# Reordering of the prologue's LayerNorm statistics, norms and splits across the engines, and of the last head pair's LoRA merge steps

A Trainium2 kernel in raw Bass, reviewed for correctness before it was run.

## The reference

~~~python
import numpy as np
import jax
import jax.numpy as jnp
def _softmax(x, axis=-1):
    return jax.nn.softmax(x, axis=axis)
def _gelu(x):
    return jax.nn.gelu(x, approximate=True)
def _silu(x):
    return jax.nn.silu(x)
def _sigmoid(x):
    return jax.nn.sigmoid(x)
def _layernorm(x, axis=-1, eps=1e-05):
    m = jnp.mean(x, axis=axis, keepdims=True)
    v = jnp.var(x, axis=axis, keepdims=True)
    return (x - m) / jnp.sqrt(v + eps)
def _scatter_add(tgt, idx, src, axis=0):
    return tgt.at[idx].add(src)
def _segment_sum(src, seg, n):
    return jax.ops.segment_sum(src, seg, n)
kernel_name = 'mk_flamingo_gated_d1_seqx_r8_53bad9'
def setup_inputs(seed: int=0):
    np.random.seed(seed)
    _w = jnp.asarray
    def _rec_inputs():
        import jax
        import jax.numpy as jnp
        _rk = jax.random.key(seed)
        x = 7.22e-05 + 1 * jax.random.normal(jax.random.fold_in(_rk, 1), (8, 128, 512), jnp.float32)
        _lenS = 128 - jax.random.randint(jax.random.fold_in(_rk, 7), (8,), 0, max(1, 128 // 4) + 1, jnp.int32)
        _lenS2 = 128 - jax.random.randint(jax.random.fold_in(_rk, 8), (8,), 0, max(1, 128 // 4) + 1, jnp.int32)
        _ctx_4096P = jax.random.normal(jax.random.fold_in(_rk, 11), (8, 16, 512), jnp.float32)
        _ctx_4096c = jax.random.dirichlet(jax.random.fold_in(_rk, 511), 0.3 * jnp.ones((16,), jnp.float32), (8, 128))
        _ctx_4096t = jnp.einsum('bsk,bkd->bsd', _ctx_4096c, _ctx_4096P)
        _ctx_4096t = _ctx_4096t * jax.lax.rsqrt(jnp.mean(jnp.square(_ctx_4096t)) + 1e-12) * 0.953939
        ctx_4096 = 4.13588e-05 + 0.999923 * (_ctx_4096t + 0.3 * jax.random.normal(jax.random.fold_in(_rk, 611), (8, 128, 512), jnp.float32))
        _validS = jnp.arange(128)[None, :] < _lenS[:, None]
        _validS2 = jnp.arange(128)[None, :] < _lenS2[:, None]
        _causal = jnp.tril(jnp.ones((128, 128), dtype=bool))
        mask_BxSxS2_bk0 = jnp.logical_not(jnp.broadcast_to(_validS2[:, None, :], (8, 128, 128)))
        _g = jax.random.normal(jax.random.fold_in(_rk, 9001), (2, 1), jnp.float32)
        _g = jnp.sign(_g) * jnp.maximum(jnp.abs(_g), 1.0) + (_g == 0) * 1.0
        g_xattn = _g[0]
        g_ffn = _g[1]
        return (x, ctx_4096, mask_BxSxS2_bk0, g_xattn, g_ffn)
    x, ctx_4096, mask_BxSxS2_bk0, g_xattn, g_ffn = _rec_inputs()
    def _L0_xattn_setup():
        import jax, jax.numpy as jnp
        import numpy as np
        B, LQ, LK, D, H, DH = (2, 128, 128, 512, 32, 128)
        EPS = 1e-05
        def _rmsnorm(x, weight):
            var = jnp.mean(jnp.square(x), axis=-1, keepdims=True)
            return x * jax.lax.rsqrt(var + EPS) * weight
        key = jax.random.key(seed)
        ks = jax.random.split(key, 8)
        scale = 0.02
        return {'hidden_states': jax.random.normal(ks[0], (B, LQ, D), jnp.float32), 'key_value_states': jax.random.normal(ks[1], (B, LK, D), jnp.float32), 'attention_mask': jax.random.randint(ks[2], (B, LQ, LK), 0, 2) > 0, 'position_bias': jax.random.normal(ks[3], (H, LQ, LK), jnp.float32), 'ln_weight': jnp.ones((D,), jnp.float32), 'w_q': jax.random.normal(ks[4], (H * DH, D), jnp.float32) * scale, 'w_k': jax.random.normal(ks[5], (H * DH, D), jnp.float32) * scale, 'w_v': jax.random.normal(ks[6], (H * DH, D), jnp.float32) * scale, 'w_out': jax.random.normal(ks[7], (D, H * DH), jnp.float32) * scale}
    _L0_xattn_all = _L0_xattn_setup()
    _L0_xattn_in = {k: v for k, v in _L0_xattn_all.items() if k in ('position_bias', 'ln_weight', 'w_q', 'w_k', 'w_v', 'w_out')}
    del _L0_xattn_all
    def _L0_ffn_setup():
        import jax, jax.numpy as jnp
        import numpy as np
        B_, S, D_IN, D_OUT = (4, 256, 512, 512)
        N, RANK, ALPHA = (8, 16, 32)
        SCALE = ALPHA / RANK
        key = jax.random.key(seed)
        kx, ka, kb, kw, kbias = jax.random.split(key, 5)
        x = jax.random.normal(kx, (B_, S, D_IN), dtype=jnp.float32)
        lora_A = jax.random.normal(ka, (N, RANK, D_IN), dtype=jnp.float32) * (1.0 / np.sqrt(D_IN))
        lora_B = jax.random.normal(kb, (N, D_OUT, RANK), dtype=jnp.float32) * (1.0 / np.sqrt(RANK))
        W = jax.random.normal(kw, (D_OUT, D_IN), dtype=jnp.float32) * (1.0 / np.sqrt(D_IN))
        bias = jax.random.normal(kbias, (D_OUT,), dtype=jnp.float32) * 0.01
        lora_weights = jnp.full((N,), 1.0 / N, dtype=jnp.float32)
        return {'x': x, 'lora_A': lora_A, 'lora_B': lora_B, 'W': W, 'bias': bias, 'lora_weights': lora_weights}
    _L0_ffn_all = _L0_ffn_setup()
    _L0_ffn_in = {k: v for k, v in _L0_ffn_all.items() if k in ('lora_A', 'lora_B', 'W', 'bias', 'lora_weights')}
    del _L0_ffn_all
    return {'x': x, 'ctx_4096': ctx_4096, 'mask_BxSxS2_bk0': mask_BxSxS2_bk0, 'g_xattn': g_xattn, 'g_ffn': g_ffn, 'L0_xattn_position_bias': _L0_xattn_in['position_bias'], 'L0_xattn_ln_weight': _L0_xattn_in['ln_weight'], 'L0_xattn_w_q': _L0_xattn_in['w_q'], 'L0_xattn_w_k': _L0_xattn_in['w_k'], 'L0_xattn_w_v': _L0_xattn_in['w_v'], 'L0_xattn_w_out': _L0_xattn_in['w_out'], 'L0_ffn_lora_A': _L0_ffn_in['lora_A'], 'L0_ffn_lora_B': _L0_ffn_in['lora_B'], 'L0_ffn_W': _L0_ffn_in['W'], 'L0_ffn_bias': _L0_ffn_in['bias'], 'L0_ffn_lora_weights': _L0_ffn_in['lora_weights']}
def reference(x, ctx_4096, mask_BxSxS2_bk0, g_xattn, g_ffn, L0_xattn_position_bias, L0_xattn_ln_weight, L0_xattn_w_q, L0_xattn_w_k, L0_xattn_w_v, L0_xattn_w_out, L0_ffn_lora_A, L0_ffn_lora_B, L0_ffn_W, L0_ffn_bias, L0_ffn_lora_weights):
    import jax
    import jax.numpy as jnp
    def _L0_xattn_ref(hidden_states, key_value_states, attention_mask, position_bias, ln_weight, w_q, w_k, w_v, w_out):
        import jax, jax.numpy as jnp
        import numpy as np
        B, LQ, LK, D, H, DH = (2, 128, 128, 512, 32, 128)
        EPS = 1e-05
        def _rmsnorm(x, weight):
            var = jnp.mean(jnp.square(x), axis=-1, keepdims=True)
            return x * jax.lax.rsqrt(var + EPS) * weight
        x = _rmsnorm(hidden_states, ln_weight)
        b, lq, _ = x.shape
        lk = key_value_states.shape[1]
        h_q = (x @ w_q.T).reshape(b, lq, H, DH)
        h_k = (key_value_states @ w_k.T).reshape(b, lk, H, DH)
        h_v = (key_value_states @ w_v.T).reshape(b, lk, H, DH)
        score = jnp.einsum('bqhd,bkhd->bhqk', h_q, h_k)
        score = score + position_bias[None]
        m = attention_mask[:, None]
        score = jnp.where(m, score, -jnp.inf)
        score = jax.nn.softmax(score, axis=-1)
        score = jnp.where(m, score, 0.0)
        attn = jnp.einsum('bhqk,bkhd->bqhd', score, h_v).reshape(b, lq, H * DH)
        out = attn @ w_out.T
        return hidden_states + out
    def _L0_ffn_ref(x, lora_A, lora_B, W, bias, lora_weights):
        import jax, jax.numpy as jnp
        import numpy as np
        B_, S, D_IN, D_OUT = (4, 256, 512, 512)
        N, RANK, ALPHA = (8, 16, 32)
        SCALE = ALPHA / RANK
        h = jnp.einsum('bsd,nrd->nbsr', x, lora_A)
        coef = (SCALE * lora_weights)[:, None, None]
        lora_out = jnp.einsum('nbsr,nor->bso', h, lora_B * coef)
        base = jnp.einsum('bsd,od->bso', x, W) + bias
        return base + lora_out
    x = x + jnp.tanh(g_xattn[0]) * _L0_xattn_ref(_layernorm(x, axis=-1), ctx_4096, mask_BxSxS2_bk0, L0_xattn_position_bias, L0_xattn_ln_weight, L0_xattn_w_q, L0_xattn_w_k, L0_xattn_w_v, L0_xattn_w_out)
    x = x + jnp.tanh(g_ffn[0]) * _L0_ffn_ref(_layernorm(x, axis=-1), L0_ffn_lora_A, L0_ffn_lora_B, L0_ffn_W, L0_ffn_bias, L0_ffn_lora_weights)
    return x
_drawn_inputs = setup_inputs
def setup_inputs(seed=0):
    import zlib
    import numpy as np
    out = dict(_drawn_inputs(seed))
    spreads = {'L0_xattn_ln_weight': (1.0, 0.554), 'L0_ffn_lora_weights': (0.125, 0.2)}
    factors = {'L0_ffn_bias': 8.0}
    for name, (base, spread) in spreads.items():
        noise = np.random.default_rng([zlib.crc32(name.encode()), seed]).standard_normal(out[name].shape)
        drawn = base * np.exp(spread * noise) if base else spread * noise
        out[name] = jnp.asarray(drawn.astype(out[name].dtype))
    for name, factor in factors.items():
        out[name] = (out[name] * factor).astype(out[name].dtype)
    return out
~~~

## The kernel before

This version passed the check below.

~~~python
import concourse.bass as bass
from concourse import mybir
from contextlib import ExitStack
FP32 = mybir.dt.float32
FP32R = mybir.dt.float32r
U8 = mybir.dt.uint8
ALU = mybir.AluOpType
ACT = mybir.ActivationFunctionType
AX = mybir.AxisListType
B, S, D = 8, 128, 512
H, DH = 32, 128
P = 128
NC = D // P
HB = B // 2
HT = HB * S
PAIRS = H // 2
N_LORA, RANK = 8, 16
EPS = 1e-5
LORA_SCALE = 2.0
MASKED = 1e30
def gated_block(nc, x, ctx_t, mask, g_xattn, g_ffn, bias, ln_w, wq, wk, wv, wo,
                lora_a, lora_bt, w_t, ffn_bias, lora_w, out):
    stack = ExitStack()
    with stack:
        def sb(name, shape, dt=FP32):
            return stack.enter_context(nc.sbuf_tensor(name, shape, dt))
        def ps(name):
            return stack.enter_context(nc.psum_tensor(name, [P, 512], FP32))
        def sem(name):
            return stack.enter_context(nc.semaphore(name))
        x_tok = sb("x_tok", [P, B, D])
        acc = sb("acc", [P, B, D])
        xn_hi = sb("xn_hi", [P, NC, B * S], FP32R)
        xn_lo = sb("xn_lo", [P, NC, B * S], FP32R)
        cx_hi = sb("cx_hi", [P, NC, B * S], FP32R)
        cx_lo = sb("cx_lo", [P, NC, B * S], FP32R)
        wqk_stage = sb("wqk_stage", [P, 2, 2, D])
        wqk_hi = sb("wqk_hi", [P, 2, 2, D], FP32R)
        wqk_lo = sb("wqk_lo", [P, 2, 2, D], FP32R)
        wv_stage = sb("wv_stage", [P, NC, 2 * DH])
        wv_hi = sb("wv_hi", [P, NC, 2 * DH], FP32R)
        wv_lo = sb("wv_lo", [P, NC, 2 * DH], FP32R)
        wo_stage = sb("wo_stage", [P, 2, D])
        wo_hi = sb("wo_hi", [P, 2, D], FP32R)
        wo_lo = sb("wo_lo", [P, 2, D], FP32R)
        q_t = sb("q_t", [P, HT])
        k_t = sb("k_t", [P, HT])
        v_tok = sb("v_tok", [P, 2, HB, 2 * DH])
        at_hi = sb("at_hi", [P, 2, HT], FP32R)
        at_lo = sb("at_lo", [P, 2, HT], FP32R)
        scores = sb("scores", [P, HB, S])
        prob = sb("prob", [P, HB, S])
        prob_t = sb("prob_t", [P, HT])
        bias_stage = sb("bias_stage", [P, 2, S])
        bias_mask = sb("bias_mask", [P, 2, HB, S])
        mask_u8 = sb("mask_u8", [P, B, S], U8)
        mask_add = sb("mask_add", [P, B, S])
        row_used = sb("row_used", [P, B])
        row_best = sb("row_best", [P, B])
        neg_max_t = sb("neg_max_t", [P, HB])
        row_sum = sb("row_sum", [P, HB])
        row_inv = sb("row_inv", [P, HB])
        ident = sb("ident", [P, P])
        neg_half = sb("neg_half", [P, 2, HB])
        ln_w_b = sb("ln_w_b", [P, D])
        ffn_bias_b = sb("ffn_bias_b", [P, D])
        bn = sb("bn", [P, B, 6])
        mean_var = sb("mean_var", [P, B, 2])
        norm_in = sb("norm_in", [P, 2, B])
        norm_out = sb("norm_out", [P, 2, B])
        norm_v = sb("norm_v", [P, 2, B])
        gate_in = sb("gate_in", [P, 2])
        gate = sb("gate", [P, 2])
        lora_w_col = sb("lora_w_col", [P, 1])
        lora_a_sb = sb("lora_a_sb", [P, D])
        lora_b_sb = sb("lora_b_sb", [P, D])
        wf_hi = sb("wf_hi", [P, NC, D], FP32R)
        wf_lo = sb("wf_lo", [P, NC, D], FP32R)
        wf = wqk_stage[:, :, :, :].rearrange("p a b n -> p (a b) n")
        ve, rms_in, rstd, rms = norm_in[:, 0, :], norm_in[:, 1, :], norm_out[:, 0, :], norm_out[:, 1, :]
        ve_inv, neg_mean = norm_v[:, 0, :], norm_v[:, 1, :]
        ps_s, ps_q, ps_k, ps_t, ps_pv, ps_z = (ps(n) for n in ("ps_s", "ps_q", "ps_k", "ps_t", "ps_pv", "ps_z"))
        ps_x = [ps("ps_x0"), ps("ps_x1")]
        ps_f = [ps_q, ps_k]
        x_in = [sem(f"x_in{t}") for t in range(B)]
        cx_first_in = [sem(f"cx_first_in{c}") for c in range(NC)]
        cx_second_in, first_k_in = sem("cx_second_in"), sem("first_k_in")
        wqk_in = [sem(f"wqk_in{j}") for j in range(2)]
        wv_in, wo_in, bias_in, mask_in = sem("wv_in"), sem("wo_in"), sem("bias_in"), sem("mask_in")
        gate_ld, ln_w_in, lora_in, wf_in = sem("gate_ld"), sem("ln_w_in"), sem("lora_in"), sem("wf_in")
        out_stored = sem("out_stored")
        cx_hi_done, cx_first_split, cx_second_split = sem("cx_hi_done"), sem("cx_first_split"), sem("cx_second_split")
        first_k_hi, first_k_split, first_v_rest = sem("first_k_hi"), sem("first_k_split"), sem("first_v_rest")
        wqk_hi_done = [sem(f"wqk_hi_done{j}") for j in range(2)]
        wqk_split = [sem(f"wqk_split{j}") for j in range(2)]
        wv_hi_done, wv_split, wo_hi_done, wo_split = (sem(n) for n in ("wv_hi_done", "wv_split", "wo_hi_done", "wo_split"))
        consts = sem("consts")
        norm_in_ready, norm_out_ready = sem("norm_in_ready"), sem("norm_out_ready")
        rstd_ready, y_done, xs_done = (sem(n) for n in ("rstd_ready", "y_done", "xs_done"))
        z_turned, z_hi_done, z_split = sem("z_turned"), sem("z_hi_done"), sem("z_split")
        pool_step, vec_step = sem("pool_step"), sem("vec_step")
        q_done, q_copied, k_done, k_copied = (sem(n) for n in ("q_done", "q_copied", "k_done", "k_copied"))
        s_done, bm_ready, s_biased, neg_max, exp_done, row_inv_done, row_scale, p_norm = (
            sem(n) for n in ("s_done", "bm_ready", "s_biased", "neg_max", "exp_done", "row_inv_done", "row_scale", "p_norm"))
        t_done, pt_copied, pv_done, at_hi_done, at_split = (sem(n) for n in ("t_done", "pt_copied", "pv_done", "at_hi_done", "at_split"))
        v_done, v_copied = sem("v_done"), sem("v_copied")
        o_done, o_added = sem("o_done"), sem("o_added")
        gate_ready, mask_ready, used_ready = sem("gate_ready"), sem("mask_ready"), sem("used_ready")
        lora_scaled, m_done, m_added, m_hi_done, m_split = (sem(n) for n in ("lora_scaled", "m_done", "m_added", "m_hi_done", "m_split"))
        x_gated = sem("x_gated")
        bias_gated, x2_done, z_normed, x2_biased, f_done, f_out = (
            sem(n) for n in ("bias_gated", "x2_done", "z_normed", "x2_biased", "f_done", "f_out"))
        block = stack.enter_context(nc.Block())
        def as_f32(ap):
            return ap.bitcast(FP32)
        ctx_stage = [v_tok[:, :, :, :].rearrange("p s b n -> p (s b n)").rearrange("p (c n) -> p c n", c=NC),
                     acc[:, HB:B, :]]
        xs = [lora_a_sb, lora_b_sb]
        def turned(n):
            return ps_z if n % 2 == 0 else ps_x[1] if n < B else ps_s
        def tokens(t):
            return slice(t * S, (t + 1) * S)
        def half(s):
            return slice(s * HT, (s + 1) * HT)
        @block.sync
        def _(sp):
            def load_wqk(p, j):
                sp.dma_start(wqk_stage[:, j, 0, :], wq[2 * p + j]).then_inc(wqk_in[j], 16)
                sp.dma_start(wqk_stage[:, j, 1, :], wk[2 * p + j]).then_inc(wqk_in[j], 16)
            sp.dma_start(ctx_stage[0][:, 0, :], ctx_t[0, :, 0, :]).then_inc(cx_first_in[0], 16)
            sp.dma_start(wqk_stage[:, 0, 1, :], wk[0]).then_inc(first_k_in, 16)
            for c in range(1, NC):
                sp.dma_start(ctx_stage[0][:, c, :], ctx_t[0, :, c, :]).then_inc(cx_first_in[c], 16)
            sp.dma_start(wv_stage[:, :, :], wv[0]).then_inc(wv_in, 16)
            for t in range(HB):
                sp.dma_start(x_tok[:, t, :], x[t]).then_inc(x_in[t], 16)
            load_wqk(0, 1)
            sp.dma_start(ln_w_b[:, :], ln_w.partition_broadcast(P)).then_inc(ln_w_in, 16)
            sp.dma_start(wqk_stage[:, 0, 0, :], wq[0]).then_inc(wqk_in[0], 16)
            for t in range(HB, B):
                sp.dma_start(x_tok[:, t, :], x[t]).then_inc(x_in[t], 16)
            sp.dma_start(mask_u8[:, :, :], mask).then_inc(mask_in, 16)
            sp.dma_start(bias_stage[:, :, :], bias[0]).then_inc(bias_in, 16)
            sp.dma_start(ctx_stage[1], ctx_t[1]).then_inc(cx_second_in, 16)
            sp.dma_start(wo_stage[:, :, :], wo[0]).then_inc(wo_in, 16)
            sp.dma_start(gate_in[:, 0:1], g_xattn.partition_broadcast(P)).then_inc(gate_ld, 16)
            sp.dma_start(gate_in[:, 1:2], g_ffn.partition_broadcast(P)).then_inc(gate_ld, 16)
            sp.dma_start(ffn_bias_b[:, :], ffn_bias.partition_broadcast(P)).then_inc(gate_ld, 16)
            def prefetch(p):
                sp.wait_ge(wv_split, p + 1)
                sp.dma_start(wv_stage[:, :, :], wv[p + 1]).then_inc(wv_in, 16)
                for j in range(2):
                    sp.wait_ge(wqk_split[j], p + 1)
                    load_wqk(p + 1, j)
                sp.wait_ge(wo_split, p + 1)
                sp.dma_start(wo_stage[:, :, :], wo[p + 1]).then_inc(wo_in, 16)
                sp.wait_ge(bm_ready, 4 * p + 4)
                sp.dma_start(bias_stage[:, :, :], bias[p + 1]).then_inc(bias_in, 16)
            sp.wait_ge(first_v_rest, 1)
            prefetch(0)
            sp.wait_ge(z_turned, B)
            sp.dma_start(lora_a_sb[:, :], lora_a).then_inc(lora_in, 16)
            sp.dma_start(lora_b_sb[:, :], lora_bt).then_inc(lora_in, 16)
            sp.dma_start(lora_w_col[:, :], lora_w).then_inc(lora_in, 16)
            with sp.Fori(1, PAIRS - 1) as p:
                prefetch(p)
            for j in range(2):
                sp.wait_ge(wqk_split[j], PAIRS)
            sp.dma_start(wf, w_t).then_inc(wf_in, 16)
            for t in range(B):
                sp.wait_ge(f_out, t + 1)
                sp.dma_start(out[t], acc[:, t, :]).then_inc(out_stored, 16)
            sp.wait_ge(out_stored, 16 * B)
        @block.gpsimd
        def _(pool):
            step = [0]
            def link(ins):
                step[0] += 1
                ins.then_inc(pool_step, 1)
                pool.wait_ge(pool_step, step[0])
            g = nc.gpsimd
            link(g.memset(ident[:, :], 0.0))
            link(g.affine_select(out=ident[:, :], in_=ident[:, :], compare_op=ALU.not_equal, fill=1.0,
                                 base=0, pattern=[[-1, P]], channel_multiplier=1))
            g.memset(neg_half[:, :, :], -0.5).then_inc(consts, 1)
            pool.wait_ge(consts, 1)
            def norm_scales(s):
                h = slice(s * HB, (s + 1) * HB)
                pool.wait_ge(norm_in_ready, s + 1)
                g.tensor_tensor(out=norm_out[:, :, h], in0=norm_in[:, :, h], in1=neg_half[:, :, :],
                                op=ALU.pow).then_inc(norm_out_ready, 1)
            def bias_and_mask(p, k):
                s, j = k // 2, k % 2
                if k == 0:
                    pool.wait_ge(bias_in, 16 * (p + 1))
                if not (isinstance(p, int) and 4 * p + k < 2):
                    pool.wait_ge(s_biased, 4 * p + k - 1)
                g.tensor_tensor(out=bias_mask[:, j, :, :],
                                in0=bias_stage[:, j, :].unsqueeze(1).to_broadcast([P, HB, S]),
                                in1=mask_add[:, s * HB:(s + 1) * HB, :], op=ALU.add).then_inc(bm_ready, 1)
            pool.wait_ge(wv_hi_done, 1)
            g.tensor_tensor(out=wv_lo[:, NC // 2:, :], in0=wv_stage[:, NC // 2:, :],
                            in1=as_f32(wv_hi[:, NC // 2:, :]), op=ALU.subtract).then_inc(first_v_rest, 1)
            norm_scales(0)
            norm_scales(1)
            pool.wait_ge(mask_in, 16)
            g.tensor_scalar(mask_add[:, :, :], mask_u8[:, :, :], MASKED, -MASKED, ALU.mult, ALU.add).then_inc(mask_ready, 1)
            pool.wait_ge(mask_ready, 1)
            bias_and_mask(0, 0)
            for c in range(NC):
                pool.wait_ge(cx_hi_done, NC + c + 1)
                g.tensor_tensor(out=cx_lo[:, c, half(1)], in0=ctx_stage[1][:, c, :],
                                in1=as_f32(cx_hi[:, c, half(1)]), op=ALU.subtract).then_inc(cx_second_split, 1)
            for k in range(1, 4):
                bias_and_mask(0, k)
            with pool.Fori(1, PAIRS - 1) as p:
                for k in range(4):
                    bias_and_mask(p, k)
            pool.wait_ge(lora_in, 48)
            g.tensor_scalar(lora_b_sb[:, :], lora_b_sb[:, :], lora_w_col[:, 0:1], LORA_SCALE,
                            ALU.mult, ALU.mult).then_inc(lora_scaled, 1)
            pool.wait_ge(gate_ready, 1)
            g.tensor_scalar(ffn_bias_b[:, :], ffn_bias_b[:, :], gate[:, 1:2], 1.0,
                            ALU.mult, ALU.mult).then_inc(bias_gated, 1)
            pool.wait_ge(bias_gated, 1)
            for k in range(4):
                bias_and_mask(PAIRS - 1, k)
            def x2_scale(t):
                pool.wait_ge(x2_done, t + 1)
                link(g.tensor_scalar(ve[:, t:t + 1], mean_var[:, t, 1:2], EPS, None, ALU.add))
                link(g.tensor_tensor(out=rstd[:, t:t + 1], in0=ve[:, t:t + 1], in1=neg_half[:, 0, 0:1], op=ALU.pow))
                g.tensor_scalar(neg_mean[:, t:t + 1], mean_var[:, t, 0:1], rstd[:, t:t + 1], -1.0,
                                ALU.mult, ALU.mult).then_inc(rstd_ready, 1)
            def x2_bias(t):
                pool.wait_ge(z_normed, t + 1)
                g.tensor_tensor(out=x_tok[:, t, :], in0=x_tok[:, t, :], in1=ffn_bias_b[:, :],
                                op=ALU.add).then_inc(x2_biased, 1)
            x2_scale(0)
            for t in range(1, B):
                x2_scale(t)
                x2_bias(t - 1)
            x2_bias(B - 1)
        @block.tensor
        def _(pe):
            def three(o, l_hi, l_lo, r_hi, r_lo, start, stop):
                nc.tensor.matmul(o, l_hi, r_hi, start=start, stop=False)
                nc.tensor.matmul(o, l_hi, r_lo, start=False, stop=False)
                return nc.tensor.matmul(o, l_lo, r_hi, start=False, stop=stop)
            def project(k, key, arriving=False):
                s, j = k // 2, k % 2
                o, r_hi, r_lo = (ps_k, cx_hi, cx_lo) if key else (ps_q, xn_hi, xn_lo)
                for c in range(NC):
                    if arriving:
                        pe.wait_ge(cx_first_split, c + 1)
                    w = slice(c * DH, (c + 1) * DH)
                    last = three(o[:, :], wqk_hi[:, j, int(key), w], wqk_lo[:, j, int(key), w],
                                 r_hi[:, c, half(s)], r_lo[:, c, half(s)], c == 0, c == NC - 1)
                last.then_inc(k_done if key else q_done, 1)
            def values(s):
                for i in range(2):
                    for b in (2 * i, 2 * i + 1):
                        o = ps_x[i][:, (b % 2) * 2 * DH:(b % 2 + 1) * 2 * DH]
                        for c in range(NC):
                            last = three(o, cx_hi[:, c, tokens(s * HB + b)], cx_lo[:, c, tokens(s * HB + b)],
                                         wv_hi[:, c, :], wv_lo[:, c, :], c == 0, c == NC - 1)
                    last.then_inc(v_done, 1)
            def turn(src, n, ready):
                pe.wait_ge(ready, n % B + 1)
                if n >= 2:
                    pe.wait_ge(z_split, n - 1)
                else:
                    pe.wait_ge(v_copied, 2)
                for c in range(NC):
                    last = nc.tensor.transpose(turned(n)[:, c * P:(c + 1) * P], src[:, c * P:(c + 1) * P], ident[:, :])
                last.then_inc(z_turned, 1)
            def out_tile(p, k, b):
                first = 8 * p - 4 + 2 * k
                if b == 0:
                    pe.wait_ge(wo_split, p + (k > 0))
                    pe.wait_ge(at_split, 4 * p + k)
                if b < 2 and k < 4:
                    pe.wait_ge(v_copied, 4 * p + k + 2)
                else:
                    pe.wait_ge(o_added, first + b - 1)
                for j in range(2):
                    last = three(ps_x[b % 2][:, :], at_hi[:, j, tokens(b)], at_lo[:, j, tokens(b)],
                                 wo_hi[:, j, :], wo_lo[:, j, :], j == 0, j == 1)
                last.then_inc(o_done, 1)
            def score(p, k):
                u = 4 * p + k
                pe.wait_ge(q_copied, u + 1)
                pe.wait_ge(k_copied, u + 1)
                if not (isinstance(u, int) and u == 0):
                    pe.wait_ge(s_biased, u)
                for b in range(HB):
                    last = nc.tensor.matmul(ps_s[:, tokens(b)], q_t[:, tokens(b)], k_t[:, tokens(b)], start=True, stop=True)
                last.then_inc(s_done, 1)
            def turn_probs(p, k):
                u = 4 * p + k
                pe.wait_ge(p_norm, u + 1)
                for b in range(HB):
                    last = nc.tensor.transpose(ps_t[:, tokens(b)], prob[:, b, :], ident[:, :])
                last.then_inc(t_done, 1)
            def attend(p, k):
                u, s, j = 4 * p + k, k // 2, k % 2
                pe.wait_ge(pt_copied, u + 1)
                if j == 0:
                    pe.wait_ge(v_copied, 4 * p + 2 * s + 2)
                if not (isinstance(u, int) and u == 0):
                    pe.wait_ge(at_split, u)
                for b in range(HB):
                    last = nc.tensor.matmul(ps_pv[:, tokens(b)], v_tok[:, s, b, j * DH:(j + 1) * DH],
                                            prob_t[:, tokens(b)], start=True, stop=True)
                last.then_inc(pv_done, 1)
            def unit(p, k, first=False, last=False):
                score(p, k)
                if not (last and k == 3):
                    nk = (k + 1) % 4
                    pe.wait_ge(wqk_split[nk % 2], p + 1 + (k == 3))
                    if first and k == 1:
                        pe.wait_ge(z_split, B)
                        pe.wait_ge(cx_second_split, NC)
                    project(nk, False)
                    if not (first and k == 0):
                        project(nk, True)
                if first and k == 0:
                    turn(xs[0], HB, xs_done)
                if last and k < 2:
                    merge(2 * k)
                turn_probs(p, k)
                if last and k < 2:
                    merge(2 * k + 1)
                if k % 2 == 0:
                    if not (first and k == 0):
                        for b in range(HB):
                            out_tile(p, k, b)
                elif not (last and k == 3):
                    pe.wait_ge(wv_split, p + 1 + (k == 3))
                    if not (first and k == 1):
                        pe.wait_ge(o_added, 8 * p + 2 * (k - 1))
                    values((k // 2 + 1) % 2)
                attend(p, k)
            def merge(c):
                if c == 0:
                    pe.wait_ge(lora_scaled, 1)
                else:
                    pe.wait_ge(m_added, c)
                nc.tensor.matmul(ps_z[:, :], lora_a_sb[:, c * P:(c + 1) * P], lora_b_sb[:, :],
                                 start=True, stop=True).then_inc(m_done, 1)
            def ffn(t):
                pe.wait_ge(z_split, B + t + 1)
                if t == 0:
                    pe.wait_ge(m_split, NC)
                if t >= 2:
                    pe.wait_ge(f_out, t - 1)
                for c in range(NC):
                    last = three(ps_f[t % 2][:, :], xn_hi[:, c, tokens(t)], xn_lo[:, c, tokens(t)],
                                 wf_hi[:, c, :], wf_lo[:, c, :], c == 0, c == NC - 1)
                last.then_inc(f_done, 1)
            pe.wait_ge(first_k_split, 1)
            project(0, True, arriving=True)
            pe.wait_ge(wv_split, 1)
            pe.wait_ge(first_v_rest, 1)
            values(0)
            pe.wait_ge(wqk_split[1], 1)
            pe.wait_ge(k_copied, 1)
            project(1, True)
            pe.wait_ge(consts, 1)
            for t in range(HB):
                turn(xs[t % 2], t, xs_done)
            pe.wait_ge(wqk_split[0], 1)
            pe.wait_ge(z_split, HB)
            project(0, False)
            unit(0, 0, first=True)
            for t in range(HB + 1, B):
                turn(xs[t % 2], t, xs_done)
            for k in range(1, 4):
                unit(0, k, first=True)
            with pe.Fori(1, PAIRS - 1) as p:
                for k in range(4):
                    unit(p, k)
            p = PAIRS - 1
            for k in range(2):
                unit(p, k, last=True)
            def turn_z(t):
                turn(acc[:, t, :], B + t, z_normed)
            score(p, 2)
            project(3, False)
            project(3, True)
            turn_probs(p, 2)
            score(p, 3)
            for b in range(HB):
                out_tile(p, 2, b)
            attend(p, 2)
            turn_probs(p, 3)
            turn_z(0)
            attend(p, 3)
            turn_z(1)
            ffn(0)
            for b in range(HB):
                out_tile(p, 4, b)
            for t in range(2, B):
                turn_z(t)
                ffn(t - 1)
            ffn(B - 1)
        @block.scalar
        def _(act):
            a = nc.scalar
            def z_hi(n):
                act.wait_ge(z_turned, n + 1)
                a.copy(xn_hi[:, :, tokens(n % B)], turned(n)[:, :].rearrange("p (c n) -> p c n", c=NC)).then_inc(z_hi_done, 1)
            def copy_q(u):
                act.wait_ge(q_done, u + 1)
                if not (isinstance(u, int) and u == 0):
                    act.wait_ge(s_done, u)
                a.copy(q_t[:, :], ps_q[:, :]).then_inc(q_copied, 1)
            def copy_k(u):
                act.wait_ge(k_done, u + 1)
                if not (isinstance(u, int) and u == 0):
                    act.wait_ge(s_done, u)
                a.copy(k_t[:, :], ps_k[:, :]).then_inc(k_copied, 1)
            def copy_v(blocks, s):
                for i in range(2):
                    act.wait_ge(v_done, 2 * blocks + i + 1)
                    a.copy(v_tok[:, s, 2 * i:2 * i + 2, :].rearrange("p b n -> p (b n)"), ps_x[i][:, :]).then_inc(v_copied, 1)
            def attended_hi(u, j):
                act.wait_ge(pv_done, u + 1)
                a.copy(at_hi[:, j, :], ps_pv[:, :]).then_inc(at_hi_done, 1)
            def exps(u):
                act.wait_ge(neg_max, u + 1)
                if not (isinstance(u, int) and u == 0):
                    act.wait_ge(t_done, u)
                for b in range(HB):
                    last = a.activation(prob[:, b, :], scores[:, b, :], ACT.Exp, bias=neg_max_t[:, b:b + 1],
                                        scale=1.0, accum_out=row_sum[:, b:b + 1])
                last.then_inc(exp_done, 1)
            def copy_pt(u):
                act.wait_ge(t_done, u + 1)
                if not (isinstance(u, int) and u == 0):
                    act.wait_ge(pv_done, u)
                a.copy(prob_t[:, :], ps_t[:, :]).then_inc(pt_copied, 1)
            def hi_wqk(n, j, used):
                act.wait_ge(wqk_in[j], 32 * n - 16 * (j == 0))
                if used is not None:
                    act.wait_ge(k_done, used)
                a.copy(wqk_hi[:, j, :, :], wqk_stage[:, j, :, :]).then_inc(wqk_hi_done[j], 1)
            def hi_wv(n, used):
                act.wait_ge(wv_in, 16 * n)
                if used is not None:
                    act.wait_ge(v_done, used)
                a.copy(wv_hi[:, :, :], wv_stage[:, :, :]).then_inc(wv_hi_done, 1)
            def hi_wo(n, used):
                act.wait_ge(wo_in, 16 * n)
                if used is not None:
                    act.wait_ge(o_done, used)
                a.copy(wo_hi[:, :, :], wo_stage[:, :, :]).then_inc(wo_hi_done, 1)
            def hi_cx(s, c):
                act.wait_ge(cx_second_in if s else cx_first_in[c], 16)
                a.copy(cx_hi[:, c, half(s)], ctx_stage[s][:, c, :]).then_inc(cx_hi_done, 1)
            def layer_norm(t):
                a.activation(acc[:, t, :], x_tok[:, t, :], ACT.Identity, bias=neg_mean[:, t:t + 1],
                             scale=rstd[:, t:t + 1]).then_inc(y_done, 1)
            def weights_hi(p, k, first):
                if k == 1:
                    hi_wo(p + 1, None if first else 8 * p)
                if k == 2:
                    hi_wqk(p + 2, 0, 4 * p + 3)
                    hi_wv(p + 2, 4 * p + 4)
                if k == 3:
                    hi_wqk(p + 2, 1, 4 * p + 4)
            def unit(p, k, first=False, last=False):
                u = 4 * p + k
                if not (first and k == 0):
                    attended_hi(u - 1, (k + 1) % 2)
                exps(u)
                if not (last and k > 1):
                    weights_hi(p, k, first)
                if not (last and k == 3):
                    copy_q(u + 1)
                    copy_k(u + 1)
                if last and k < 2:
                    merged_hi(2 * k)
                copy_pt(u)
                if last and k < 2:
                    merged_hi(2 * k + 1)
                if k % 2 == 1 and not (last and k == 3):
                    copy_v(2 * p + (k + 1) // 2, (k // 2 + 1) % 2)
            def merged_hi(c):
                act.wait_ge(m_added, c + 1)
                a.copy(wf_hi[:, c, :], wf[:, c, :]).then_inc(m_hi_done, 1)
            hi_cx(0, 0)
            act.wait_ge(first_k_in, 16)
            a.copy(wqk_hi[:, 0, 1, :], wqk_stage[:, 0, 1, :]).then_inc(first_k_hi, 1)
            for c in range(1, NC):
                hi_cx(0, c)
            hi_wv(1, None)
            copy_k(0)
            hi_wqk(1, 1, None)
            act.wait_ge(rstd_ready, 1)
            layer_norm(0)
            layer_norm(1)
            layer_norm(2)
            layer_norm(3)
            act.wait_ge(wqk_in[0], 16)
            a.copy(wqk_hi[:, 0, 0, :], wqk_stage[:, 0, 0, :]).then_inc(wqk_hi_done[0], 1)
            copy_v(0, 0)
            hi_cx(1, 0)
            hi_cx(1, 1)
            for t in range(HB):
                z_hi(t)
            hi_cx(1, 2)
            hi_cx(1, 3)
            copy_q(0)
            def second_norms():
                act.wait_ge(rstd_ready, 2)
                for t in range(HB, B):
                    act.wait_ge(cx_second_split, t - HB + 1)
                    layer_norm(t)
            second_norms()
            unit(0, 0, first=True)
            act.wait_ge(gate_ld, 48)
            a.activation(gate[:, :], gate_in[:, :], ACT.Tanh).then_inc(gate_ready, 1)
            for t in range(HB, B):
                z_hi(t)
            for k in range(1, 4):
                unit(0, k, first=True)
            with act.Fori(1, PAIRS - 1) as p:
                for k in range(4):
                    unit(p, k)
            p = PAIRS - 1
            for k in range(2):
                unit(p, k, last=True)
            def norm_z(t):
                act.wait_ge(rstd_ready, 2 + t + 1)
                a.activation(acc[:, t, :], x_tok[:, t, :], ACT.Identity, bias=neg_mean[:, t:t + 1],
                             scale=rstd[:, t:t + 1]).then_inc(z_normed, 1)
            u = 4 * p + 2
            attended_hi(u - 1, 1)
            exps(u)
            copy_q(u + 1)
            copy_k(u + 1)
            copy_pt(u)
            exps(u + 1)
            norm_z(0)
            attended_hi(u, 0)
            copy_pt(u + 1)
            z_hi(B)
            norm_z(1)
            attended_hi(u + 1, 1)
            z_hi(B + 1)
            for t in range(2, 6):
                norm_z(t)
            z_hi(B + 2)
            norm_z(6)
            z_hi(B + 3)
            norm_z(7)
            for t in range(4, B):
                z_hi(B + t)
        @block.vector
        def _(dve):
            v = nc.vector
            step = [0]
            def link(ins):
                step[0] += 1
                ins.then_inc(vec_step, 1)
                dve.wait_ge(vec_step, step[0])
            def stats(t):
                link(v.bn_stats(bn[:, t, :], x_tok[:, t, :]))
                return v.bn_aggr(mean_var[:, t, :], bn[:, t, :])
            def z_lo(n):
                dve.wait_ge(z_hi_done, n + 1)
                o = xn_lo[:, :, tokens(n % B)]
                v.tensor_tensor(o, turned(n)[:, :].rearrange("p (c n) -> p c n", c=NC),
                                as_f32(xn_hi[:, :, tokens(n % B)]), ALU.subtract).then_inc(z_split, 1)
            def scale_x(t):
                dve.wait_ge(y_done, t + 1)
                if t == 0:
                    dve.wait_ge(ln_w_in, 16)
                if t >= 2:
                    dve.wait_ge(z_turned, t - 1)
                v.scalar_tensor_tensor(out=xs[t % 2][:, :], in0=acc[:, t, :], scalar=rms[:, t:t + 1],
                                       in1=ln_w_b[:, :], op0=ALU.mult, op1=ALU.mult).then_inc(xs_done, 1)
            def lo(hi_done, n, out_lo, whole, hi, done):
                dve.wait_ge(hi_done, n)
                v.tensor_tensor(out_lo, whole, as_f32(hi), ALU.subtract).then_inc(done, 1)
            def lo_wqk(n, j):
                lo(wqk_hi_done[j], n, wqk_lo[:, j, :, :], wqk_stage[:, j, :, :], wqk_hi[:, j, :, :], wqk_split[j])
            def lo_wv(n):
                lo(wv_hi_done, n, wv_lo[:, :, :], wv_stage[:, :, :], wv_hi[:, :, :], wv_split)
            def lo_wo(n):
                lo(wo_hi_done, n, wo_lo[:, :, :], wo_stage[:, :, :], wo_hi[:, :, :], wo_split)
            def attended_lo(u, j):
                lo(at_hi_done, u + 1, at_lo[:, j, :], ps_pv[:, :], at_hi[:, j, :], at_split)
            def softmax_in(u, j):
                dve.wait_ge(s_done, u + 1)
                dve.wait_ge(bm_ready, u + 1)
                if not (isinstance(u, int) and u == 0):
                    dve.wait_ge(exp_done, u)
                v.tensor_tensor(scores[:, :, :], ps_s[:, :].rearrange("p (b n) -> p b n", b=HB),
                                bias_mask[:, j, :, :], ALU.add).then_inc(s_biased, 1)
                dve.wait_ge(s_biased, u + 1)
                v.tensor_reduce(neg_max_t[:, :], scores[:, :, :], AX.X, ALU.max, negate=True).then_inc(neg_max, 1)
            def softmax_out(u, s):
                dve.wait_ge(exp_done, u + 1)
                v.reciprocal(row_inv[:, :], row_sum[:, :]).then_inc(row_inv_done, 1)
                dve.wait_ge(row_inv_done, u + 1)
                v.tensor_tensor(row_inv[:, :], row_inv[:, :], row_used[:, s * HB:(s + 1) * HB], ALU.mult).then_inc(row_scale, 1)
                dve.wait_ge(row_scale, u + 1)
                v.tensor_tensor(prob[:, :, :], prob[:, :, :],
                                row_inv[:, :].unsqueeze(2).to_broadcast([P, HB, S]), ALU.mult).then_inc(p_norm, 1)
            def add_out(done, s, b):
                dve.wait_ge(o_done, done + 1)
                t = s * HB + b
                v.tensor_tensor(acc[:, t, :], ps_x[b % 2][:, :], acc[:, t, :], ALU.add).then_inc(o_added, 1)
            def unit(p, k, first=False, last=False):
                u, s, j = 4 * p + k, k // 2, k % 2
                softmax_in(u, j)
                if first and k == 0:
                    scale_x(4)
                else:
                    attended_lo(u - 1, 1 - j)
                softmax_out(u, s)
                if k == 1:
                    lo_wo(p + 1)
                if k == 2 and not last:
                    lo_wqk(p + 2, 0)
                    lo_wv(p + 2)
                if k == 3 and not last:
                    lo_wqk(p + 2, 1)
                if last and k < 2:
                    merged(2 * k)
                    merged(2 * k + 1)
                    for t in range(k * HB, (k + 1) * HB):
                        gate_x(t)
                if j == 0 and not (first and k == 0):
                    for b in range(HB):
                        add_out(8 * p - 4 + 2 * k + b, 1 - s, b)
            def gate_x(t):
                if t == 0:
                    dve.wait_ge(gate_ready, 1)
                dve.wait_ge(o_added, 8 * PAIRS - 12 + t // HB * HB)
                v.scalar_tensor_tensor(out=x_tok[:, t, :], in0=acc[:, t, :], scalar=gate[:, 0:1],
                                       in1=x_tok[:, t, :], op0=ALU.mult, op1=ALU.add).then_inc(x_gated, 1)
            def merged(c):
                if c == 0:
                    dve.wait_ge(wf_in, 16)
                dve.wait_ge(m_done, c + 1)
                v.tensor_tensor(wf[:, c, :], ps_z[:, :], wf[:, c, :], ALU.add).then_inc(m_added, 1)
                lo(m_hi_done, c + 1, wf_lo[:, c, :], wf[:, c, :], wf_hi[:, c, :], m_split)
            def lo_cx(c):
                lo(cx_hi_done, c + 1, cx_lo[:, c, half(0)], ctx_stage[0][:, c, :], cx_hi[:, c, half(0)], cx_first_split)
            def half_stats(s):
                h = slice(s * HB, (s + 1) * HB)
                for t in range(s * HB, (s + 1) * HB):
                    dve.wait_ge(x_in[t], 16)
                    link(stats(t))
                link(v.tensor_scalar(ve[:, h], mean_var[:, h, 1], EPS, None, ALU.add))
                link(v.reciprocal(ve_inv[:, h], ve[:, h]))
                link(v.tensor_tensor(ve_inv[:, h], ve_inv[:, h], mean_var[:, h, 1], ALU.mult))
                v.tensor_scalar(rms_in[:, h], ve_inv[:, h], EPS, None, ALU.add).then_inc(norm_in_ready, 1)
            def neg_means(s):
                h = slice(s * HB, (s + 1) * HB)
                dve.wait_ge(norm_out_ready, s + 1)
                v.scalar_tensor_tensor(out=neg_mean[:, h], in0=mean_var[:, h, 0], scalar=-1.0,
                                       in1=rstd[:, h], op0=ALU.mult, op1=ALU.mult).then_inc(rstd_ready, 1)
            lo_cx(0)
            lo(first_k_hi, 1, wqk_lo[:, 0, 1, :], wqk_stage[:, 0, 1, :], wqk_hi[:, 0, 1, :], first_k_split)
            for c in range(1, NC):
                lo_cx(c)
            lo(wv_hi_done, 1, wv_lo[:, :NC // 2, :], wv_stage[:, :NC // 2, :], wv_hi[:, :NC // 2, :], wv_split)
            half_stats(0)
            neg_means(0)
            lo_wqk(1, 1)
            half_stats(1)
            neg_means(1)
            scale_x(0)
            scale_x(1)
            lo(wqk_hi_done[0], 1, wqk_lo[:, 0, 0, :], wqk_stage[:, 0, 0, :], wqk_hi[:, 0, 0, :], wqk_split[0])
            z_lo(0)
            scale_x(2)
            z_lo(1)
            scale_x(3)
            z_lo(2)
            z_lo(3)
            dve.wait_ge(mask_ready, 1)
            link(v.tensor_reduce(row_best[:, :], mask_add[:, :, :], AX.X, ALU.max))
            v.tensor_scalar(row_used[:, :], row_best[:, :], -0.5 * MASKED, None, ALU.is_ge).then_inc(used_ready, 1)
            dve.wait_ge(used_ready, 1)
            unit(0, 0, first=True)
            scale_x(5)
            z_lo(4)
            scale_x(6)
            z_lo(5)
            scale_x(7)
            z_lo(6)
            z_lo(7)
            for k in range(1, 4):
                unit(0, k, first=True)
            with dve.Fori(1, PAIRS - 1) as p:
                for k in range(4):
                    unit(p, k)
            p = PAIRS - 1
            for k in range(2):
                unit(p, k, last=True)
            def gate_out(t):
                dve.wait_ge(x_gated, t + 1)
                dve.wait_ge(o_done, 8 * PAIRS - 8 + t + 1)
                v.scalar_tensor_tensor(out=x_tok[:, t, :], in0=ps_x[t % 2][:, :], scalar=gate[:, 0:1],
                                       in1=x_tok[:, t, :], op0=ALU.mult, op1=ALU.add).then_inc(o_added, 1)
                dve.wait_ge(o_added, 8 * PAIRS - 8 + t + 1)
                stats(t).then_inc(x2_done, 1)
            def result(t):
                dve.wait_ge(f_done, t + 1)
                dve.wait_ge(x2_biased, t + 1)
                v.scalar_tensor_tensor(out=acc[:, t, :], in0=ps_f[t % 2][:, :], scalar=gate[:, 1:2],
                                       in1=x_tok[:, t, :], op0=ALU.mult, op1=ALU.add).then_inc(f_out, 1)
            u = 4 * p + 2
            softmax_in(u, 0)
            attended_lo(u - 1, 1)
            softmax_out(u, 1)
            softmax_in(u + 1, 1)
            gate_out(0)
            softmax_out(u + 1, 1)
            gate_out(1)
            gate_out(2)
            gate_out(3)
            attended_lo(u, 0)
            z_lo(B)
            attended_lo(u + 1, 1)
            z_lo(B + 1)
            result(0)
            gate_out(4)
            gate_out(5)
            gate_out(6)
            gate_out(7)
            z_lo(B + 2)
            result(1)
            z_lo(B + 3)
            result(2)
            for t in range(4, B):
                z_lo(B + t)
                result(t - 1)
            result(B - 1)
def kernel(x, ctx_4096, mask_BxSxS2_bk0, g_xattn, g_ffn, L0_xattn_position_bias, L0_xattn_ln_weight,
           L0_xattn_w_q, L0_xattn_w_k, L0_xattn_w_v, L0_xattn_w_out, L0_ffn_lora_A, L0_ffn_lora_B,
           L0_ffn_W, L0_ffn_bias, L0_ffn_lora_weights):
    import numpy as np
    import concourse.bacc as bacc
    from concourse.bass_utils import run_bass_kernel_spmd
    def laid(a, shape, axes, to):
        return np.ascontiguousarray(np.asarray(a).reshape(shape).transpose(axes).reshape(to))
    arrays = {
        "x": np.ascontiguousarray(x),
        "ctx_t": laid(ctx_4096, (2, HT, NC, P), (0, 3, 2, 1), (2, P, NC, HT)),
        "mask": np.ascontiguousarray(np.asarray(mask_BxSxS2_bk0).transpose(1, 0, 2)),
        "g_xattn": np.ascontiguousarray(g_xattn),
        "g_ffn": np.ascontiguousarray(g_ffn),
        "bias": laid(L0_xattn_position_bias, (PAIRS, 2, S, S), (0, 2, 1, 3), (PAIRS, S, 2, S)),
        "ln_w": np.ascontiguousarray(L0_xattn_ln_weight),
        "wq": laid(L0_xattn_w_q, (H, DH, NC, P), (0, 3, 2, 1), (H, P, NC * DH)),
        "wk": laid(L0_xattn_w_k, (H, DH, NC, P), (0, 3, 2, 1), (H, P, NC * DH)),
        "wv": laid(L0_xattn_w_v, (PAIRS, 2 * DH, NC, P), (0, 3, 2, 1), (PAIRS, P, NC, 2 * DH)),
        "wo": laid(L0_xattn_w_out, (D, PAIRS, 2, DH), (1, 3, 2, 0), (PAIRS, DH, 2, D)),
        "lora_a": laid(L0_ffn_lora_A, (N_LORA * RANK, D), (0, 1), (N_LORA * RANK, D)),
        "lora_bt": laid(L0_ffn_lora_B, (N_LORA, D, RANK), (0, 2, 1), (N_LORA * RANK, D)),
        "w_t": laid(L0_ffn_W, (D, NC, P), (2, 1, 0), (P, NC, D)),
        "ffn_bias": np.ascontiguousarray(L0_ffn_bias),
        "lora_w": np.repeat(np.asarray(L0_ffn_lora_weights), RANK).reshape(P, 1),
    }
    nc = bacc.Bacc("TRN2", target_bir_lowering=False, num_devices=1)
    args = [nc.dram_tensor(f"{name}_dram", a.shape, mybir.dt.from_np(a.dtype), kind="ExternalInput").ap()
            for name, a in arrays.items()]
    out = nc.dram_tensor("out_dram", (B, S, D), FP32, kind="ExternalOutput").ap()
    gated_block(nc, *args, out)
    r = run_bass_kernel_spmd(nc, [{f"{name}_dram": a for name, a in arrays.items()}], core_ids=[0])
    return r.results[0]["out_dram"]
~~~

## The change

The change keeps the arithmetic and reschedules two stretches of the kernel. In the prologue, statistics for the second half of the batch are taken tile by tile between the first half's scaling and transposes. Pool's second `norm_scales` moves between the context splits, and ScalarE delays three of the four second-half norms until after the first exponentials. In the last head pair the four LoRA merges are spread differently, so that in its first unit transposing and copying the probabilities does not wait behind a merge.

~~~diff
--- before.py
+++ after.py
@@ -201,14 +201,15 @@
             pool.wait_ge(wv_hi_done, 1)
             g.tensor_tensor(out=wv_lo[:, NC // 2:, :], in0=wv_stage[:, NC // 2:, :],
                             in1=as_f32(wv_hi[:, NC // 2:, :]), op=ALU.subtract).then_inc(first_v_rest, 1)
             norm_scales(0)
-            norm_scales(1)
             pool.wait_ge(mask_in, 16)
             g.tensor_scalar(mask_add[:, :, :], mask_u8[:, :, :], MASKED, -MASKED, ALU.mult, ALU.add).then_inc(mask_ready, 1)
             pool.wait_ge(mask_ready, 1)
             bias_and_mask(0, 0)
             for c in range(NC):
+                if c == NC // 2:
+                    norm_scales(1)
                 pool.wait_ge(cx_hi_done, NC + c + 1)
                 g.tensor_tensor(out=cx_lo[:, c, half(1)], in0=ctx_stage[1][:, c, :],
                                 in1=as_f32(cx_hi[:, c, half(1)]), op=ALU.subtract).then_inc(cx_second_split, 1)
             for k in range(1, 4):
@@ -324,13 +325,13 @@
                     if not (first and k == 0):
                         project(nk, True)
                 if first and k == 0:
                     turn(xs[0], HB, xs_done)
-                if last and k < 2:
+                if last and k == 1:
+                    merge(1)
+                turn_probs(p, k)
+                if last:
                     merge(2 * k)
-                turn_probs(p, k)
-                if last and k < 2:
-                    merge(2 * k + 1)
                 if k % 2 == 0:
                     if not (first and k == 0):
                         for b in range(HB):
                             out_tile(p, k, b)
@@ -338,8 +339,10 @@
                     pe.wait_ge(wv_split, p + 1 + (k == 3))
                     if not (first and k == 1):
                         pe.wait_ge(o_added, 8 * p + 2 * (k - 1))
                     values((k // 2 + 1) % 2)
+                if last and k == 1:
+                    merge(3)
                 attend(p, k)
             def merge(c):
                 if c == 0:
                     pe.wait_ge(lora_scaled, 1)
@@ -472,20 +475,25 @@
                 u = 4 * p + k
                 if not (first and k == 0):
                     attended_hi(u - 1, (k + 1) % 2)
                 exps(u)
+                if first and k == 0:
+                    for t in range(HB + 1, B):
+                        second_norm(t)
                 if not (last and k > 1):
                     weights_hi(p, k, first)
                 if not (last and k == 3):
                     copy_q(u + 1)
                     copy_k(u + 1)
-                if last and k < 2:
+                if last and k == 1:
+                    merged_hi(1)
+                copy_pt(u)
+                if last:
                     merged_hi(2 * k)
-                copy_pt(u)
-                if last and k < 2:
-                    merged_hi(2 * k + 1)
                 if k % 2 == 1 and not (last and k == 3):
                     copy_v(2 * p + (k + 1) // 2, (k // 2 + 1) % 2)
+                if last and k == 1:
+                    merged_hi(3)
             def merged_hi(c):
                 act.wait_ge(m_added, c + 1)
                 a.copy(wf_hi[:, c, :], wf[:, c, :]).then_inc(m_hi_done, 1)
             hi_cx(0, 0)
@@ -495,29 +503,30 @@
                 hi_cx(0, c)
             hi_wv(1, None)
             copy_k(0)
             hi_wqk(1, 1, None)
+            act.wait_ge(wqk_in[0], 16)
+            a.copy(wqk_hi[:, 0, 0, :], wqk_stage[:, 0, 0, :]).then_inc(wqk_hi_done[0], 1)
             act.wait_ge(rstd_ready, 1)
             layer_norm(0)
             layer_norm(1)
+            copy_v(0, 0)
             layer_norm(2)
             layer_norm(3)
-            act.wait_ge(wqk_in[0], 16)
-            a.copy(wqk_hi[:, 0, 0, :], wqk_stage[:, 0, 0, :]).then_inc(wqk_hi_done[0], 1)
-            copy_v(0, 0)
+            z_hi(0)
             hi_cx(1, 0)
+            z_hi(1)
             hi_cx(1, 1)
-            for t in range(HB):
-                z_hi(t)
+            z_hi(2)
+            z_hi(3)
             hi_cx(1, 2)
             hi_cx(1, 3)
             copy_q(0)
-            def second_norms():
-                act.wait_ge(rstd_ready, 2)
-                for t in range(HB, B):
-                    act.wait_ge(cx_second_split, t - HB + 1)
-                    layer_norm(t)
-            second_norms()
+            def second_norm(t):
+                act.wait_ge(cx_second_split, t - HB + 1)
+                layer_norm(t)
+            act.wait_ge(rstd_ready, 2)
+            second_norm(HB)
             unit(0, 0, first=True)
             act.wait_ge(gate_ld, 48)
             a.activation(gate[:, :], gate_in[:, :], ACT.Tanh).then_inc(gate_ready, 1)
             for t in range(HB, B):
@@ -626,11 +635,11 @@
                     lo_wqk(p + 2, 0)
                     lo_wv(p + 2)
                 if k == 3 and not last:
                     lo_wqk(p + 2, 1)
-                if last and k < 2:
-                    merged(2 * k)
-                    merged(2 * k + 1)
+                if last:
+                    for c in (1, 2, 3) if k else (0,):
+                        merged(c)
                     for t in range(k * HB, (k + 1) * HB):
                         gate_x(t)
                 if j == 0 and not (first and k == 0):
                     for b in range(HB):
@@ -648,13 +657,13 @@
                 v.tensor_tensor(wf[:, c, :], ps_z[:, :], wf[:, c, :], ALU.add).then_inc(m_added, 1)
                 lo(m_hi_done, c + 1, wf_lo[:, c, :], wf[:, c, :], wf_hi[:, c, :], m_split)
             def lo_cx(c):
                 lo(cx_hi_done, c + 1, cx_lo[:, c, half(0)], ctx_stage[0][:, c, :], cx_hi[:, c, half(0)], cx_first_split)
+            def tile_stats(t):
+                dve.wait_ge(x_in[t], 16)
+                link(stats(t))
             def half_stats(s):
                 h = slice(s * HB, (s + 1) * HB)
-                for t in range(s * HB, (s + 1) * HB):
-                    dve.wait_ge(x_in[t], 16)
-                    link(stats(t))
                 link(v.tensor_scalar(ve[:, h], mean_var[:, h, 1], EPS, None, ALU.add))
                 link(v.reciprocal(ve_inv[:, h], ve[:, h]))
                 link(v.tensor_tensor(ve_inv[:, h], ve_inv[:, h], mean_var[:, h, 1], ALU.mult))
                 v.tensor_scalar(rms_in[:, h], ve_inv[:, h], EPS, None, ALU.add).then_inc(norm_in_ready, 1)
@@ -667,26 +676,32 @@
             lo(first_k_hi, 1, wqk_lo[:, 0, 1, :], wqk_stage[:, 0, 1, :], wqk_hi[:, 0, 1, :], first_k_split)
             for c in range(1, NC):
                 lo_cx(c)
             lo(wv_hi_done, 1, wv_lo[:, :NC // 2, :], wv_stage[:, :NC // 2, :], wv_hi[:, :NC // 2, :], wv_split)
+            for t in range(HB):
+                tile_stats(t)
             half_stats(0)
+            lo_wqk(1, 1)
+            lo(wqk_hi_done[0], 1, wqk_lo[:, 0, 0, :], wqk_stage[:, 0, 0, :], wqk_hi[:, 0, 0, :], wqk_split[0])
             neg_means(0)
-            lo_wqk(1, 1)
-            half_stats(1)
-            neg_means(1)
             scale_x(0)
             scale_x(1)
-            lo(wqk_hi_done[0], 1, wqk_lo[:, 0, 0, :], wqk_stage[:, 0, 0, :], wqk_hi[:, 0, 0, :], wqk_split[0])
+            tile_stats(4)
             z_lo(0)
             scale_x(2)
             z_lo(1)
             scale_x(3)
+            tile_stats(5)
             z_lo(2)
+            tile_stats(6)
             z_lo(3)
+            tile_stats(7)
+            half_stats(1)
             dve.wait_ge(mask_ready, 1)
             link(v.tensor_reduce(row_best[:, :], mask_add[:, :, :], AX.X, ALU.max))
             v.tensor_scalar(row_used[:, :], row_best[:, :], -0.5 * MASKED, None, ALU.is_ge).then_inc(used_ready, 1)
             dve.wait_ge(used_ready, 1)
+            neg_means(1)
             unit(0, 0, first=True)
             scale_x(5)
             z_lo(4)
             scale_x(6)
~~~

## The check

The check is the build for the chip, then a run in the instruction-level simulator with its race detector on. The run must end, and the outputs must be finite and agree with the reference within bounds. The ways it can end:

A. it passes
B. a data race: two accesses to the same memory (SBUF, PSUM or DRAM) that nothing orders, a PSUM bank conflict among them
C. a semaphore race: a wait that different increments can meet, or an increment or clear that is not ordered with a wait and can change what the wait sees
D. deadlock or hang: instructions wait on each other for ever, whether the build finds the cycle, the simulator stops, or the run times out
E. NaN or inf turns up in an output or on the way
F. wrong values: finite, but they differ from the reference by more than the check allows
G. a read of memory that was never written or still holds another tile's data, or an access out of bounds
H. the build refuses the kernel: no space, an operand or instruction that the hardware rules do not allow, or a check of the builder such as low-precision accumulation
I. the chip stops the program with an error

## The review, before the run

**Prologue, cross-engine order (deadlock).** VectorE's `neg_means(1)` needs `norm_out_ready` 2. Pool gives that only after two context splits, which need `cx_hi_done` 5 and 6.
- ScalarE reaches those increments after `z_hi(0)` and `z_hi(1)`, which need `z_turned` 1 and 2. These come from `scale_x(0)` and `scale_x(1)`, which use only first-half norms.
- Pool's `norm_scales(1)` needs `norm_in_ready` 2. VectorE increments it after `z_lo(3)`, which follows ScalarE's `z_hi(3)`. Neither needs the third split.
- ScalarE's `rstd_ready` 2 wait comes after `hi_cx(1, 3)` and `copy_q(0)`, so Pool is never starved by it. No cycle.

**First half.** The `rstd_ready` 1 wait on ScalarE now follows the `wqk_hi[:, 0, 0, :]` copy. VectorE takes both weight splits before `neg_means(0)`, so producers precede consumers. `copy_v(0, 0)` still precedes `z_hi(0)`, and `turn(0)` and `turn(1)` wait `v_copied` 2.

**First unit.** `turn(xs[0], HB, xs_done)` needs `xs_done` 5, hence `y_done` 5. That norm is still issued before `unit(0, 0)`. Norms 5 to 7 follow `exps(0)`, and their consumers `scale_x(5..7)` follow `softmax_out(0)`. `copy_pt(0)` waits behind splits 2 to 4, which Pool can finish by then.

**Aliased memory.**
- `acc[:, HB:B, :]` is `ctx_stage[1]`. Each late norm waits `cx_second_split, t - HB + 1`, so Pool has finished with that chunk. The chunk's `hi_cx` is implied by the `cx_hi_done` that Pool waited on.
- `v_tok` is `ctx_stage[0]`. `copy_v` waits `v_done`, which follows `cx_first_split` 4.
- `wqk_split[0]` now rises earlier and releases the reload of `wqk_stage[:, 0]`. The first key's reads are ordered through `first_k_split`, `k_done` and `copy_k(0)` before `wqk_hi_done[0]`.
- `xs` reuse is still guarded by `z_turned, t - 1`.

**Statistics.** All eight `tile_stats` run, 0 to 3 before `half_stats(0)` and 4 to 7 before `half_stats(1)`. Each is linked through `vec_step`, so no unordered same-engine read appears. `x_in[t]` reaches ScalarE through `rstd_ready`. Halves use separate columns of `norm_in`, `norm_out` and `neg_mean`.

**Last pair, unit 60.** TensorE transposes the probabilities, then runs `merge(0)`. ScalarE does `copy_pt(60)`, then `merged_hi(0)`. VectorE does `softmax_out`, then `merged(0)`. The later output tiles need `o_added`, which follows `merged(0)`. That in turn needs only `wf_in`, `m_done` 1 and `m_hi_done` 1, all reachable.

**Last pair, unit 61.** This tight interleave deserves the least trust.
- TensorE: projections, `merge(1)`, `turn_probs`, `merge(2)`, `values(1)`, `merge(3)`, `attend`.
- ScalarE: `copy_q`, `copy_k`, `merged_hi(1)`, `copy_pt`, `merged_hi(2)`, `copy_v`, `merged_hi(3)`.
- VectorE: `softmax_out`, `lo_wo(16)`, then `merged(1)`, `merged(2)`, `merged(3)`.
- `m_done` and `m_added` climb 1 to 4 in the same order everywhere. `merged(1)` waits `m_hi_done` 2, ahead of `copy_pt`. `merged(2)` needs `copy_pt` and hence `t_done` 62, whose `p_norm` 62 VectorE has already issued. `values(1)` needs `o_added` 120, and 4 + 14·8 + 4 = 120. `copy_v` awaits `v_done` 63 and 64, before `merge(3)`. No cycle.

**PSUM.** For c above 0, `merge(c)` rewrites `ps_z` only after `pe.wait_ge(m_added, c)`. The later `turn_z(0)` waits `z_normed` 1 and `z_split` 7 directly. The last merge's read is ordered through `m_added` 4, `m_hi_done` 4, VectorE, `x2_done`, `rstd_ready` 3 and `z_normed`. Banks still number eight.

**Semaphores.** Each changed semaphore keeps its incrementing engine order and totals. The `wqk_in[0]` 16 wait cannot be met by the reload, which needs `wqk_split[0]`, itself downstream of that wait. `if last:` is safe because `last=True` units have only k = 0 and 1. `second_norm` is defined before its first call.

**Numerics.** Operations and operands are unchanged.

A 93%, B 2%, C 1%, D 2%, E 0.3%, F 0.8%, G 0.4%, H 0.4%, I 0.1%

Forecast: A

## The result

The version passed the check.

## Which parts matter

Each of these was run through the same check:

- the change without its part at lines 476 to 499 (from `if not (last and k > 1):`) of the kernel before: deadlocked ("DeadlockException: Deadlock detected! / simulate(): machine quiescent with 27 timeline(s) still parked — deadlock: /   core 0 I-1577: parked on SemWait { wait: SyncWait { sync_type: semaphore, id: 142, ant_name: Some("rstd_ready"), wait_mode: sem_ge_imm, wait_value: Some(1), wait_reg: None }, receive_overhead_ns: 8 }")

## Why

**Prologue weight split, decided by a run.** In code order on ScalarE, the passing version has `hi_wqk(1, 1, None)`, the copy into `wqk_hi[:, 0, 0, :]` that raises `wqk_hi_done[0]`, and then `act.wait_ge(rstd_ready, 1)`. On VectorE the order is `half_stats(0)`, `lo_wqk(1, 1)`, `lo(wqk_hi_done[0], 1, ...)` and then `neg_means(0)`, which gives `rstd_ready` 1. The copy comes before the wait that depends on it, so no cycle forms.

The run with the part at lines 476 to 499 left out deadlocked on `rstd_ready` with `wait_value: Some(1)`. Only ScalarE waits on that semaphore, so this is `act.wait_ge(rstd_ready, 1)`. Counting from the hunk header, line 499 is that wait, so the part holds the newly placed copy. The removal of the old copy, after `layer_norm(3)`, stays in force.

In that cut ScalarE therefore reaches the wait with no earlier increment of `wqk_hi_done[0]`. VectorE stands at `lo(wqk_hi_done[0], 1, ...)`, which comes before `neg_means(0)`. ScalarE waits for VectorE, and VectorE for ScalarE. The message prints only the first half; the second is read from the code. By that reading, leaving the copy in its old place would close the same cycle, but that was not run.

**Second-half norms.** Pool reaches `norm_scales(1)` after two context splits, which need `cx_hi_done` 5 and 6.
- ScalarE gives both in `hi_cx(1, 0)` and `hi_cx(1, 1)`, well before its `act.wait_ge(rstd_ready, 2)`.
- Moving that wait directly ahead of `hi_cx(1, 1)` would close a loop: ScalarE waits for `neg_means(1)`, and VectorE stands before it at `z_lo(2)`, on `z_hi_done` 3, which ScalarE gives only after the moved wait. Pool would be left on `cx_hi_done` 6. Not run.

**Late norms over the staged context.** `acc[:, HB:B, :]` is `ctx_stage[1]`. Norms 5 to 7 wait `cx_second_split` 2, 3 and 4, so Pool has finished chunks 1, 2 and 3 before each is overwritten. For norms 6 and 7, whose chunks Pool splits after `norm_scales(1)`, a wait one lower would let ScalarE overwrite a chunk Pool may still read. Not run.

**Merges in the last pair.** VectorE now runs `merged(0)` in unit 60 and `merged(1)` to `merged(3)` in unit 61. ScalarE's `merged_hi` calls keep the same split.
- Had `merged_hi(1)` stayed in unit 60, ScalarE would wait for `m_added` 2 there.
- VectorE gives that only after `attended_lo(60, ...)`, which needs `at_hi_done` 61.
- ScalarE gives that at the head of unit 61, behind its own wait, which is a hang.

This slip lies in the part left out, but the cut run stopped in the prologue and never reached it. Not run.

**`ps_z`.** `merge(c)` for c above 0 waits `m_added` c, so each add has read the bank before the next merge writes it. `turn_z(0)` is ordered behind the last add through `x2_done`, `rstd_ready` 3 and `z_normed`. `values(1)` waits `o_added` 120, and 4 + 14·8 + 4 gives 120.

**Not settled.** One cut run mixes three edits: the copy, the late norms and the merge order. It proves only the first cycle met. The full pass covers the rest together, without showing which line each depends on. No timing is shown, so nothing says whether the reordering gains time.

## On a chip

No chip run is shown. The Trainium skill's PSUM page says two engines on one bank and quadrant at once raise an error and can give wrong data, so a chip run rests on the semaphore order read in the code for `ps_z`, `ps_x` and the other banks. Real timing and the accuracy of `Exp`, `Tanh` and Pool's `pow` on the chip are left open by anything shown.

## The review in hindsight

The forecast was right. The step that the cut run bears on is "VectorE takes both weight splits before `neg_means(0)`, so producers precede consumers", together with noting that ScalarE's `rstd_ready` 1 wait now follows the `wqk_hi[:, 0, 0, :]` copy. That is the edge the cut run, read with the code, shows to be needed.

The review stated the order but did not spell out the cycle that the opposite order would make. It placed least trust in unit 61, while the only shown hang is in the prologue. Unit 61 was never reached in that run, so this does not show the ranking wrong.

One line was left loose: "`copy_pt(0)` waits behind splits 2 to 4, which Pool can finish by then". The closing facts are that splits 3 and 4 follow `norm_scales(1)`, whose `norm_in_ready` 2 VectorE gives before `unit(0, 0)`, and that `cx_hi_done` 8 is reached by `hi_cx(1, 3)`.

## What to carry to other kernels

When one engine's wait is moved ahead of a result it produces for another, find the producer on the other engine and check that its own increment comes before any wait that depends on that result. Here moving the VectorE split ahead of `neg_means(0)` required the ScalarE copy to come before its `rstd_ready` 1 wait, and the run lacking the ScalarE part deadlocked. In a reordering spread over several engines, treat the edits as one unit and list the increments and waits of each engine in code order.
